# A change to a kernel

A Trainium2 kernel in raw Bass. Each change is traced through the code before it is run; then its result is given, and at the end why.

## The inputs

From the reference program:

~~~python
kernel_name = 'mk_xattn_ffn_d2_seqx_r4_6bf1f6'
~~~

The reference program's inputs, by name, type and shape:

~~~text
x: float32 [16, 128, 512]
ctx_2048: float32 [16, 128, 512]
L0_xattn_Wi: float32 [1536, 16]
L0_xattn_bi: float32 [16]
L0_xattn_Wf: float32 [1536, 16]
L0_xattn_bf: float32 [16]
L0_xattn_ln_scale: float32 [512]
L0_ffn_rms_weight: float32 [512]
L0_ffn_router_w: float32 [512, 8]
L0_ffn_w_gate: float32 [8, 512, 256]
L0_ffn_w_up: float32 [8, 512, 256]
L0_ffn_w_down: float32 [8, 256, 512]
L0_ffn_sw_gate: float32 [512, 256]
L0_ffn_sw_up: float32 [512, 256]
L0_ffn_sw_down: float32 [256, 512]
L1_xattn_q_w: float32 [512, 2048]
L1_xattn_q_b: float32 [2048]
L1_xattn_k_w: float32 [512, 2048]
L1_xattn_k_b: float32 [2048]
L1_xattn_v_w: float32 [512, 2048]
L1_xattn_v_b: float32 [2048]
L1_xattn_ki_w: float32 [512, 2048]
L1_xattn_ki_b: float32 [2048]
L1_xattn_vi_w: float32 [512, 2048]
L1_xattn_vi_b: float32 [2048]
L1_xattn_o_w: float32 [2048, 512]
L1_xattn_o_b: float32 [512]
L1_xattn_nq_s: float32 [2048]
L1_xattn_nkt_s: float32 [2048]
L1_xattn_nki_s: float32 [2048]
L1_ffn_weight: float32 [512, 512]
L1_ffn_bias: float32 [512]
~~~

## The kernel

This version passes the check below. Parts that the changes do not touch are left out, as marked.

~~~python
from contextlib import ExitStack
import numpy as np
import concourse.bass as bass
from concourse import mybir
F32 = mybir.dt.float32
F32R = mybir.dt.float32r
BF16 = mybir.dt.bfloat16
U32 = mybir.dt.uint32
ALU = mybir.AluOpType
ACT = mybir.ActivationFunctionType
AX = mybir.AxisListType.X
P = 128
B, S, D = 16, 128, 512
T = B * S
# ... lines 15 to 17 left out
N = GB * S
H0, DH0 = 16, 32
E, F = 8, 256
FC = F // P
TILES = 2 * T // P + E - 1
# ... lines 23 to 28 left out
        self.eng, self.sem, self.base, self.done, self.i, self.per = eng, sem, 0, 0, 0, 0
# ... lines 30 to 38 left out
class Phase:
# ... lines 40 to 49 left out
    def sb(self, name, shape, dt=F32):
        return self.stack.enter_context(self.nc.sbuf_tensor(f"{self.name}_{name}", shape, dt))
    def sem(self, name):
        self.sems.append(self.nc.alloc_semaphore(name=f"{self.name}_{name}"))
        return self.sems[-1]
    def hold(self, eng, sem):
        eng.sem_inc(sem, 1)
# ... lines 57 to 60 left out
def three_passes(nc, out, lead_l, trail_l, lead_r, trail_r, first, last):
    nc.tensor.matmul(out, lead_l, lead_r, start=first, stop=False)
    nc.tensor.matmul(out, lead_l, trail_r, start=False, stop=False)
    return nc.tensor.matmul(out, trail_l, lead_r, start=False, stop=last)
# ... lines 65 to 101 left out
def gates(nc, K, M, ctx_dram, Wi, bi, Wf, bf):
    with Phase(nc, "gates") as ph:
        sb, sem = ph.sb, ph.sem
# ... lines 105 to 109 left out
        keep = sb("keep", [32, GB, S])
# ... lines 111 to 127 left out
        held_act = sem("held_act")
        block = ph.block()
        ps = K.ps
# ... lines 131 to 156 left out
        def _(act):
# ... lines 158 to 163 left out
            def body(g, first):
                for c in range(C):
                    act.wait_ge(turned, FIRST + g * (2 * C) + c + 1)
                    ph.hold(act, held_act)
                    nc.scalar.activation(M.ctxT[:, c, bass.ds(g * N, N)], ps[:, c, :], ACT.Copy).then_inc(cT_done, 1)
# ... lines 169 to 181 left out
            nc.scalar.activation(M.g[0:32, :], grow[:], ACT.Copy).then_inc(g_lead, 1)
            for kind in range(2):
                act.wait_ge(nat_T, kind + 1)
                nc.scalar.activation(M.nat[:, kind].rearrange("p g b h -> p (g b) h"),
                                     ps[:, kind, :].rearrange("p (n h) -> p n h", h=32)[:, :, 0:H0],
                                     ACT.Copy).then_inc(nat_done, 1)
# ... lines 188 to 190 left out
        def _(dve):
# ... lines 192 to 203 left out
            def decays(g):
                cols = bass.ds(g * N, N)
                dve.wait_ge(sp_done, g + 1)
                nc.vector.tensor_tensor(logf[:], f_min[32:64, :], f_abs[32:64, :], ALU.subtract).then_inc(logf_done, 1)
# ... lines 208 to 234 left out
            nc.vector.tensor_tensor(M.g[32:64, :], grow[:], M.g[0:32, :].bitcast(F32), ALU.subtract).then_inc(g_trail, 1)
# ... lines 236 to 268 left out
def heads(nc, K, M, ctx_dram, ln_scale, blank_dram):
# ... lines 270 to 272 left out
    with Phase(nc, "heads") as ph:
        sb, sem = ph.sb, ph.sem
# ... lines 275 to 298 left out
        held_act, held_pool, held_pe, held_sp, held_dve = (
            sem("held_act"), sem("held_pool"), sem("held_pe"), sem("held_sp"), sem("held_dve"))
# ... lines 301 to 310 left out
        ps = K.ps
# ... lines 312 to 378 left out
        def _(act):
            act.wait_ge(masks, 1)
            act.wait_ge(qz_blank, 1)
            nc.scalar.activation(pick[:], ident2[:], ACT.Copy).then_inc(pick_done, 1)
            def keys(g, c):
                nc.scalar.activation(kT[:, c, :], M.ctxT[:, c, bass.ds(g * N, N)], ACT.Copy).then_inc(kT_done, 1)
            def query(g, h):
                c, j = divmod(h, 4)
                r = slice(32 * j, 32 * j + 32)
                nc.scalar.activation(qz[r, c % 2, j, :], M.xnT[r, c, bass.ds(g * N, N)], ACT.Copy).then_inc(qz_done, 1)
# ... lines 389 to 397 left out
            def pair(g, k):
                act.wait_ge(pv, g * PER + 2 * k + 2)
                if k == 0 and not (isinstance(g, int) and g == 0):
                    act.wait_ge(norm_done, FIRST + g - 1)
                ph.hold(act, held_act)
                nc.scalar.activation(hraw[:, bass.ds(half(g), 1), :, 2 * k:2 * k + 2, :].rearrange("p a b j e -> p (a b) j e"),
                                     ps[:, 2 + k % 2, 0:GB * 2 * (DH0 + 1)].rearrange("p (b j e) -> p b j e", b=GB, j=2),
                                     ACT.Copy).then_inc(h_done, 1)
# ... lines 406 to 409 left out
            def square(g):
                act.wait_ge(centred, g + 1)
                act.wait_ge(res_done, FIRST + g)
                ph.hold(act, held_act)
# ... lines 414 to 417 left out
            def body(g, first):
                for n in range(PER):
                    exp(g, n + 2, first)
                    if n % 2 == 0:
                        if n:
                            pair(g, n // 2 - 1)
                        elif not first:
                            pair(g - 1, PAIRS - 1)
                    if n % 4 == 2:
                        act.wait_ge(qk, g * PAIRS + (n // 4) * 2 + 2)
                        ph.hold(act, held_act)
                        keys(after(g, PER)[0], n // 4)
                    if n or not first:
                        act.wait_ge(qk, g * PAIRS + (n - 1) // 4 * 2 + 2)
                        ph.hold(act, held_act)
# ... lines 433 to 447 left out
            with act.Fori(1, G) as g:
                body(g, False)
            pair(G - 1, PAIRS - 1)
# ... lines 451 to 455 left out
        def _(dve):
            own = Own(dve, own_dve)
            def argument(g, n):
                g1, h = after(g, n)
                dve.wait_ge(gb, g * PER + n + 1)
                nc.vector.tensor_tensor(arg[:, n % 2], M.nat[:, 0, bass.ds(g1, 1), :, h:h + 1].rearrange("p a b h -> p (a b) h")
                                        .broadcast_to([P, GB, S]),
                                        ps[:, n % 2, :].rearrange("p (b s) -> p b s", b=GB),
                                        ALU.subtract).then_inc(arg_done, 1)
# ... lines 465 to 504 left out
            with dve.Fori(1, G) as g:
# ... lines 506 to 537 left out
        def _(pe):
# ... lines 539 to 583 left out
            with pe.Fori(1, G) as g:
# ... lines 585 to 594 left out
def turn(nc, K, ph, block, stage, lead, trail, ctx_dram=None, rms=None, logits=None, router=None, normal=None):
    sb, sem = ph.sb, ph.sem
# ... lines 597 to 603 left out
    loaded_w, own_dve, held, held_act = sem("turn_loaded_w"), sem("turn_own_dve"), sem("turn_held"), sem("turn_held_act")
# ... lines 605 to 610 left out
    ps = K.ps
    @block.sync
    def _(sp):
        if rms is not None:
            sp.dma_start(wcol[:], rms.rearrange("(c p) -> p c", p=P), allow_slow_non_contiguous=True).then_inc(loaded_w, 16)
            sp.dma_start(rw[:], router.rearrange("(c p) e -> p c e", p=P)).then_inc(loaded_w, 16)
            with sp.Fori(0, G // 2) as i:
# ... lines 618 to 631 left out
    def _(dve):
# ... lines 633 to 635 left out
        own = Own(dve, own_dve)
# ... lines 637 to 644 left out
        def stage_rows(i, q):
# ... lines 646 to 649 left out
            for b in range(GB):
                g4 = (i * 2 + q) * GB + b
                ins = nc.vector.tensor_scalar(
                    stage[:, q, b, :], K.x[:, bass.ds(g4, 1), :].rearrange("p a d -> p (a d)"),
                    mv[:, bass.ds(g4, 1), 0:1].rearrange("p a d -> p (a d)"), scale[:, bass.ds(g4, 1)],
                    ALU.subtract, ALU.mult)
            ins.then_inc(staged, 1)
        def body(i, more):
            for q in range(2):
                cols = bass.ds((i * 2 + q) * N, N)
                for c in range(C):
                    dve.wait_ge(lead_done, i * (2 * C) + q * C + c + 1)
                    src = ps[:, c + 4 * q, :] if rms is None else plain[:, q, c, :]
                    nc.vector.tensor_tensor(trail[:, c, cols], src, lead[:, c, cols].bitcast(F32),
                                            ALU.subtract).then_inc(trail_done, 1)
# ... lines 665 to 669 left out
        with dve.Fori(0, G // 2 - 1) as i:
# ... lines 671 to 673 left out
    def _(act):
# ... lines 675 to 679 left out
        with act.Fori(0, G // 2) as i:
            for q in range(2):
                cols = bass.ds((i * 2 + q) * N, N)
                for c in range(C):
                    act.wait_ge(turned, i * (2 * C) + q * C + c + 1)
                    if rms is None:
                        ph.hold(act, held_act)
                        nc.scalar.activation(lead[:, c, cols], ps[:, c + 4 * q, :], ACT.Copy).then_inc(lead_done, 1)
                    else:
# ... lines 689 to 693 left out
                        ph.hold(act, held_act)
                        nc.scalar.activation(lead[:, c, cols], plain[:, q, c, :], ACT.Copy).then_inc(lead_done, 1)
            if rms is not None:
                for q in range(2):
                    act.wait_ge(logit_mm, 2 + i * 2 + q + 1)
                    ph.hold(act, held_act)
# ... lines 700 to 703 left out
    def _(pe):
        pe.sem_inc(logit_mm, 2)
        with pe.Fori(0, G // 2) as i:
# ... lines 707 to 733 left out
def choose(nc, K, R, ph, block, bank, logits):
    sb, sem = ph.sb, ph.sem
# ... lines 736 to 741 left out
    number = sb("number", [P, B, E])
    tile_number = sb("tile_number", [P, TILES + 1, E])
    tile_size = sb("tile_size", [P, E, B])
    before = sb("before", [P, P])
    keep = sb("keep", [P, E, B])
# ... lines 747 to 755 left out
    passed = sb("passed", [P, TILES + 1, E])
    whose = sb("whose", [P, TILES + 1])
# ... lines 758 to 762 left out
    def _(pool):
        iota = lambda t, pattern: nc.gpsimd.iota(t[:], pattern=pattern, base=0, channel_multiplier=0,
                                                 allow_small_or_imprecise_dtypes=True)
        iota(number, [[0, B], [1, E]])
        iota(tile_number, [[1, TILES + 1], [0, E]])
        iota(tile_size, [[0, E], [P, B]])
        nc.gpsimd.memset(keep[:], 1.0).then_inc(blank, 1)
# ... lines 770 to 772 left out
        nc.gpsimd.memset(keep[:, :, 0:1], 0.0).then_inc(numbered, 1)
# ... lines 774 to 778 left out
    def _(dve):
        own = Own(dve, own_dve)
        wide = lambda v: v.unsqueeze(2).broadcast_to([P, B, E])
        own(nc.vector.tensor_reduce(row[:], logits[:], AX, ALU.max))
        nc.vector.tensor_tensor(logits[:], logits[:], wide(row[:]), ALU.subtract).then_inc(shifted, 1)
# ... lines 784 to 795 left out
        for j in range(2):
            ins = nc.vector.tensor_tensor(chosen[:, j], number[:], wide(pos[:, :, j]), ALU.is_equal)
# ... lines 798 to 806 left out
        own(nc.vector.tensor_tensor_scan(flat(incl), flat(keep), flat(count), 0.0, ALU.mult, ALU.add))
        nc.vector.tensor_tensor(excl[:], incl[:], count[:], ALU.subtract)
# ... lines 809 to 811 left out
        own(nc.vector.tensor_tensor(base[:], tiles_incl[:], tiles[:], ALU.subtract))
# ... lines 813 to 824 left out
        own(nc.vector.tensor_tensor(passed[:], tiles_incl[:].unsqueeze(1).broadcast_to([P, TILES + 1, E]),
# ... lines 826 to 829 left out
    def counts(pe):
        pe.wait_ge(both_done, 1)
        pe.wait_ge(numbered, 1)
        flat = both[:].rearrange("p b e -> p (b e)")
        nc.tensor.matmul(counts_of[:, 0], before[:], flat, start=True, stop=True)
        nc.tensor.matmul(counts_of[:, 1], K.ones[:], flat, start=True, stop=True).then_inc(counted, 1)
    return counts, placed, slots_done
SHARED = 2 * C * F + FC * D
def shared_weights(nc, ph, block, raw, weights):
    loaded = ph.sem("shared_loaded")
    @block.gpsimd
    def _(pool):
        for w, at, n in zip(weights, (0, C * F, 2 * C * F), (C * F, C * F, FC * D)):
# ... lines 843 to 845 left out
def shared_expert(nc, K, R, lead, trail, normal, logits, rows_dram, raw):
    CH = SHARED // 512
    UP, DOWN = C * F, 2 * C * F
    with Phase(nc, "shared") as ph:
        sb, sem = ph.sb, ph.sem
        wl = sb("wl", [P, CH * 512], F32R)
        wt = sb("wt", [P, CH * 512], F32R)
        gated = sb("gated", [P, FC, N])
        hid = sb("hid", [P, FC, N])
        hl = sb("hl", [P, 2, FC, N], F32R)
        ht = sb("ht", [P, 2, FC, N], F32R)
        wl_done, wt_done, sorted_rows = sem("wl_done"), sem("wt_done"), sem("sorted_rows")
        gu, silu_done, hid_done, hl_done, ht_done = sem("gu"), sem("silu_done"), sem("hid_done"), sem("hl_done"), sem("ht_done")
        down, acc_done = sem("down"), sem("acc_done")
        block = ph.block()
        ps = K.ps
        @block.scalar
        def _(act):
            for k in range(CH):
                cols = slice(k * 512, (k + 1) * 512)
                nc.scalar.activation(wl[:, cols], raw[:, cols], ACT.Copy).then_inc(wl_done, 1)
        @block.vector
        def _(dve):
            for k in range(CH):
                dve.wait_ge(wl_done, k + 1)
                cols = slice(k * 512, (k + 1) * 512)
                nc.vector.tensor_tensor(wt[:, cols], raw[:, cols], wl[:, cols].bitcast(F32), ALU.subtract
                                        ).then_inc(wt_done, 1)
        counts, placed, slots_done = choose(nc, K, R, ph, block, 7, logits)
# ... lines 875 to 886 left out
        def _(act):
            for u in range(G):
                for f in range(FC):
                    act.wait_ge(gu, 2 * u + f + 1)
                    if u:
                        act.wait_ge(hid_done, 2 * u + f - 1)
                    nc.scalar.activation(gated[:, f, :], ps[:, 2 * f, :], ACT.Silu).then_inc(silu_done, 1)
                for f in range(FC):
                    act.wait_ge(hid_done, 2 * u + f + 1)
                    if u >= 2:
                        act.wait_ge(down, 4 * (u - 1))
                    nc.scalar.activation(hl[:, u % 2, f, :], hid[:, f, :], ACT.Copy).then_inc(hl_done, 1)
        @block.vector
        def _(dve):
            def add(u):
                for b in range(GB):
                    dve.wait_ge(down, 4 * u + b + 1)
                    xb = K.x[:, u * GB + b, :]
                    nc.vector.tensor_tensor(xb, xb, ps[:, 4 + b, :], ALU.add).then_inc(acc_done, 1)
            for u in range(G):
                for f in range(FC):
                    dve.wait_ge(silu_done, 2 * u + f + 1)
                    if u:
                        dve.wait_ge(ht_done, 2 * u)
                    nc.vector.tensor_tensor(hid[:, f, :], gated[:, f, :], ps[:, 2 * f + 1, :],
                                            ALU.mult).then_inc(hid_done, 1)
                for f in range(FC):
                    dve.wait_ge(hl_done, 2 * u + f + 1)
                    dve.wait_ge(hid_done, 2 * u + f + 1)
                    nc.vector.tensor_tensor(ht[:, u % 2, f, :], hid[:, f, :], hl[:, u % 2, f, :].bitcast(F32),
                                            ALU.subtract).then_inc(ht_done, 1)
# ... lines 918 to 921 left out
        def _(pe):
            def up(u):
                cols = slice(u * N, (u + 1) * N)
                for f in range(FC):
                    if u:
                        pe.wait_ge(hid_done, 2 * u + f - 1)
                    for bank, at in ((2 * f, 0), (2 * f + 1, UP)):
                        if u == 0:
                            pe.wait_ge(wt_done, 4 if at else 2)
                        for c in range(C):
                            w = slice(at + c * F + f * P, at + c * F + (f + 1) * P)
                            ins = three_passes(nc, ps[:, bank, :], wl[:, w], wt[:, w], lead[:, c, cols],
                                               trail[:, c, cols], c == 0, c == C - 1)
                    ins.then_inc(gu, 1)
                    if u == 0 and f == 0:
                        counts(pe)
            def down_product(u):
                pe.wait_ge(ht_done, 2 * u + 2)
                for b in range(GB):
# ... lines 941 to 947 left out
                    for f in range(FC):
                        w = slice(DOWN + f * D, DOWN + (f + 1) * D)
                        ins = three_passes(nc, ps[:, 4 + b, :], hl[:, u % 2, f, rows], ht[:, u % 2, f, rows],
                                           wl[:, w], wt[:, w], f == 0, f == FC - 1)
                    ins.then_inc(down, 1)
# ... lines 953 to 957 left out
def routed_experts(nc, K, R, rows_dram, hid_dram, y_dram, rms, weights):
    GU, DN = C * 2 * F, FC * D
    HALF = GU // 2
    FIRST_EXPERTS = E // 2
    DEEP = 4
    ALL_READY = 8
    with Phase(nc, "routed") as ph:
        sb, sem = ph.sb, ph.sem
        w = sb("w", [P, E, 2, GU], F32R)
        wd = w[:].rearrange("p e k n -> p (e k n)")[:, 0:E * 2 * DN].rearrange("p (e k n) -> p e k n", e=E, k=2)
        raw = sb("raw", [P, 2, GU])
        raw_dn = raw[:].rearrange("p k (q n) -> p (k q) n", n=DN)
        rows = sb("rows", [P, DEEP, D])
        h = rows[:, 0:2]
        gated = rows[:, 2].rearrange("p (k n) -> p k n", k=2)
        hid = rows[:, 3].rearrange("p (k n) -> p k n", k=2)
# ... lines 974 to 993 stand in the diff
        ps = K.ps
        def number(t):
            return t[0] * 4 + t[1]
        def move(t, d):
            m = t[1] + d
            return t[0] + m // 4, m % 4
        def pair(t):
            return t[0] * 2 + t[1] // 2
        def counts(t, least):
            return not isinstance(t[0], int) or number(t) >= least
        def slots(eng, slot, skip=0):
            for m in range(skip, 3):
                slot((0, m))
            with eng.Fori(0, (TILES - 3) // 4) as k:
                for m in range(3, 7):
                    slot((k + m // 4, m % 4))
        LAST = ((TILES - 1) // 4, (TILES - 1) % 4)
        def load_gate_up(eng, e, loaded):
            for w_in, where in ((weights[0], 0), (weights[1], F)):
                eng.dma_start(raw[:, e % 2].rearrange("p (c f) -> p c f", f=2 * F)[:, :, where:where + F],
# ... lines 1014 to 1018 left out
        def _(sp):
            def load_rows(t):
                n = number(t)
                if counts(t, 2):
                    sp.wait_ge(turned, n - 1)
                    ph.hold(sp, held_sp)
                sp.dma_start(h[:, t[1] % 2, :], rows_dram[bass.ds(n * P, P), :]).then_inc(h_loaded[t[1] % 2], 16)
            load_rows((0, 0))
            load_gate_up(sp, 0, raw_loaded)
            load_rows((0, 1))
            load_gate_up(sp, 1, raw_loaded)
            for e in range(2, FIRST_EXPERTS):
                sp.wait_ge(ready, e - 1)
                load_gate_up(sp, e, raw_loaded)
            slots(sp, load_rows, skip=2)
# ... lines 1034 to 1044 stand in the diff
                sp.wait_ge(y_done, n + 1)
                ph.hold(sp, held_sp)
                sp.dma_start(y_dram[bass.ds(n * P, P), :], rows[:, m, :]).then_inc(y_stored[m], 16)
            for m in range(DEEP):
                load_ring((0, m))
            store_y((0, 0))
            for m in range(4, 7):
                load_ring((1, m - 4))
                store_y((0, m - 3))
            with sp.Fori(1, TILES // 4) as k:
# ... lines 1055 to 1057 left out
            for m in range(3):
                store_y((TILES // 4, m))
            for m in range(DEEP):
                sp.wait_ge(y_stored[m], (TILES - m + DEEP - 1) // DEEP * 16)
        @block.gpsimd
        def _(pool):
            def cut_by_pool(to, src, n):
# ... lines 1065 to 1068 left out
                for c in cols[:-1]:
                    nc.gpsimd.tensor_tensor(to[:, 1, c], src[:, c], to[:, 0, c].bitcast(F32), ALU.subtract
                                            ).then_inc(own_pool, 1)
                c = cols[-1]
                return n + 2 * len(cols) - 1, nc.gpsimd.tensor_tensor(to[:, 1, c], src[:, c], to[:, 0, c].bitcast(F32),
                                                                       ALU.subtract)
# ... lines 1075 to 1088 left out
            for e in range(4):
                if e % 2 == 0:
                    pool.wait_ge(gu, (e // 2 + 1) * (T // P) + 1)
# ... lines 1092 to 1097 left out
        def _(act):
            act.dma_start(wcol[:], rms.rearrange("(c p) -> p c", p=P), allow_slow_non_contiguous=True).then_inc(col_loaded, 16)
            nc.scalar.activation(K.scrap[:], K.ones[:, 0:1], ACT.Silu)
            def cut_gate_up(e):
                act.wait_ge(raw_loaded[e % 2], (e // 2 + 1) * 32)
                for k in range(2):
                    cols = slice(k * HALF, (k + 1) * HALF)
                    nc.scalar.activation(w[:, e, 0, cols], raw[:, e % 2, cols], ACT.Copy).then_inc(lead_cut, 1)
            def lead_of(t):
                n, par = number(t), t[1] % 2
                act.wait_ge(turned, n + 1)
                if counts(t, 2):
                    act.wait_ge(gu, n - 1)
                ph.hold(act, held_act)
                for c in range(C):
                    ins = nc.scalar.activation(lead[:, par, c, :], ps[:, par, c * P:(c + 1) * P], ACT.Copy,
                                               scale=wcol[:, c:c + 1])
                ins.then_inc(lead_done, 1)
            def silu(t):
                n, par = number(t), t[1] % 2
                act.wait_ge(gu, n + 1)
                if counts(t, 2):
# ... lines 1120 to 1146 stand in the diff
            act.wait_ge(col_loaded, 16)
            lead_of((0, 0))
# ... lines 1149 to 1162 stand in the diff
                if counts(t, DEEP):
# ... lines 1164 to 1179 stand in the diff
                for k in range(2):
                    cols = slice(k * HALF, (k + 1) * HALF)
                    dve.wait_ge(lead_cut, 2 * e + k + 1)
                    ins = nc.vector.tensor_tensor(w[:, e, 1, cols], raw[:, e % 2, cols], w[:, e, 0, cols].bitcast(F32),
                                                  ALU.subtract)
                ins.then_inc(ready, 1)
            def trail_of(t):
                n, par = number(t), t[1] % 2
                dve.wait_ge(lead_done, n + 1)
                for c in range(C):
                    ins = nc.vector.scalar_tensor_tensor(trail[:, par, c, :], ps[:, par, c * P:(c + 1) * P], wcol[:, c:c + 1],
                                                         lead[:, par, c, :].bitcast(F32), ALU.mult, ALU.subtract)
                ins.then_inc(trail_done, 1)
            def hidden(t):
                n, par = number(t), t[1] % 2
                dve.wait_ge(silu_done, n + 1)
                if counts(t, 2):
                    dve.wait_ge(hid_turned, n - 1)
# ... lines 1198 to 1212 stand in the diff
            dve.wait_ge(col_loaded, 16)
            trail_of((0, 0))
# ... lines 1215 to 1221 stand in the diff
                if e == 4:
# ... lines 1223 to 1229 stand in the diff
                return pe.value_load(R.expert[0:1, bass.ds(number(t), 1)], min_val=0, max_val=E - 1)
            def turn_rows(t):
                n, par = number(t), t[1] % 2
                pe.wait_ge(h_loaded[par], pair(t) * 16 + 16)
                if counts(t, 2):
                    pe.wait_ge(trail_done, n - 1)
                for c in range(C):
                    ins = nc.tensor.transpose(ps[:, par, c * P:(c + 1) * P], h[:, par, c * P:(c + 1) * P], K.ident[:])
                ins.then_inc(turned, 1)
            def gate_up(t, e):
                n, par = number(t), t[1] % 2
                pe.wait_ge(ready, e + 1)
                pe.wait_ge(trail_done, n + 1)
                if counts(t, 2):
                    pe.wait_ge(hid_done, n - 1)
                own = lambda k, c: w[:, bass.ds(e, 1), k, c * 2 * F:(c + 1) * 2 * F].rearrange("p a n -> p (a n)")
                for c in range(C):
                    ins = three_passes(nc, ps[:, 2 + par, :], lead[:, par, c, :], trail[:, par, c, :], own(0, c),
                                       own(1, c), c == 0, c == C - 1)
                    if c == 1 and counts(t, 1):
                        turn_hidden(move(t, -1))
                ins.then_inc(gu, 1)
            def turn_hidden(t):
# ... lines 1253 to 1259 stand in the diff
            def down_product(t, e):
                n, m = number(t), t[1]
                if n < ALL_READY:
# ... lines 1263 to 1274 stand in the diff
                e = expert_of(t)
                turn_rows(move(t, 1))
                gate_up(t, e)
            turn_rows((0, 0))
            for m in range(3):
                up_slot((0, m))
            with pe.Fori(0, (TILES - 7) // 4) as k:
                for m in range(3, 7):
                    up_slot((k + m // 4, m % 4))
            for m in range(3, 7):
                t = ((TILES - 7) // 4 + m // 4, m % 4)
                e = expert_of(t)
                if t != LAST:
                    turn_rows(move(t, 1))
                gate_up(t, e)
            for n in range(TILES):
                t = (n // 4, n % 4)
                down_product(t, expert_of(t))
                if n == 1:
                    turn_hidden(LAST)
def combine(nc, K, R, y_dram, L, w_dram):
    RING = 4
    with Phase(nc, "combine") as ph:
# ... lines 1298 to 1306 left out
        ps = K.ps
# ... lines 1308 to 1320 left out
        def _(act):
            act.wait_ge(loaded, 16)
            nc.scalar.activation(size[:], w[:], ACT.Abs, accum_out=rows[:]).then_inc(abs_done, 1)
            for c in range(C):
                act.wait_ge(turned, c + 1)
                nc.scalar.activation(L.ternT[:, c, :], ps[:, c, :], ACT.Copy).then_inc(copied, 1)
# ... lines 1327 to 1339 left out
        def _(dve):
# ... lines 1341 to 1348 left out
            def threes():
                nc.vector.scalar_tensor_tensor(flat(tern), flat(w), edge[:, 0:1], flat(low), ALU.is_gt, ALU.subtract
# ... lines 1351 to 1369 left out
def project(nc, K, name, lead, trail, ctx_dram, w_dram, b_dram, out_dram, rstd, ahead=()):
    W2 = 2 * P
    with Phase(nc, name) as ph:
        sb, sem = ph.sb, ph.sem
# ... lines 1374 to 1384 left out
        held_act, held_sp, ahead_loaded = sem("held_act"), sem("held_sp"), sem("ahead_loaded")
        block = ph.block()
        ps = K.ps
# ... lines 1388 to 1390 left out
        def _(sp):
            def load(pair):
                sp.dma_start(raw[:], w_dram[:, bass.ds(pair * W2, W2)].rearrange("(c p) n -> p c n", p=P)
# ... lines 1394 to 1398 left out
            with sp.Fori(0, H1 // 4) as i:
                for p in range(2):
                    sp.wait_ge(wt_done, (i * 2 + p + 1) * 2)
                    ph.hold(sp, held_sp)
# ... lines 1403 to 1409 left out
        def _(pool):
            def cut(pair, p):
                pool.wait_ge(raw_loaded, (pair + 1) * 16)
# ... lines 1413 to 1417 left out
            with pool.Fori(0, H1 // 4) as i:
                for p in range(2):
                    pool.wait_ge(product, FIRST + i * UN + 8 * p)
                    cut(i * 2 + p + 1, 1 - p)
        @block.scalar
        def _(act):
# ... lines 1424 to 1426 left out
            for k in range(2):
                nc.scalar.activation(halves(k)(wl[:, 0]), halves(k)(raw[:]), ACT.Copy).then_inc(wl_done, 1)
            act.wait_ge(bias_loaded, 16)
            with act.Fori(0, H1 // 4) as i:
                for n in range(UN):
# ... lines 1432 to 1436 left out
                    ph.hold(act, held_act)
# ... lines 1438 to 1440 left out
                    ph.hold(act, held_act)
# ... lines 1442 to 1452 left out
        def _(dve):
            for first in (acc_done,):
                dve.sem_inc(first, FIRST)
            def cut(pair, p):
                for k in range(2):
                    dve.wait_ge(wl_done, pair * 2 + k + 1)
                    nc.vector.tensor_tensor(halves(k)(wt[:, p]), halves(k)(raw[:]), halves(k)(wl[:, p]).bitcast(F32),
                                            ALU.subtract).then_inc(wt_done, 1)
            cut(0, 0)
            dve.wait_ge(blank, 1)
            with dve.Fori(0, H1 // 4) as i:
                for n in range(UN):
# ... lines 1465 to 1469 left out
                    if n % 8 == 1:
                        p = n // 8
                        dve.wait_ge(product, FIRST + i * UN + 8 * p)
                        cut(i * 2 + p + 1, 1 - p)
# ... lines 1474 to 1476 left out
        def _(pe):
# ... lines 1478 to 1480 left out
            with pe.Fori(0, H1 // 4) as i:
                for n in range(UN):
# ... lines 1483 to 1489 left out
                    for c in range(C):
                        ins = three_passes(nc, ps[:, n % 8, :], wl[:, p, c, w], wt[:, p, c, w], lead[:, c, cols],
# ... lines 1492 to 1498 left out
def values(nc, K, lead, trail, w_dram, v_dram):
    with Phase(nc, "values") as ph:
        sb, sem = ph.sb, ph.sem
# ... lines 1502 to 1511 left out
        ps = K.ps
        QUADS = H1 // 4
        @block.sync
        def _(sp):
# ... lines 1516 to 1522 left out
            with sp.Fori(0, QUADS // 2) as i:
                for p in range(2):
                    sp.wait_ge(wt_done, (i * 2 + p + 1) * C)
                    ph.hold(sp, held_sp)
# ... lines 1527 to 1538 left out
        def _(pool):
            def cut(quad, p):
# ... lines 1541 to 1544 left out
            with pool.Fori(0, QUADS // 2) as i:
                for p in range(2):
                    pool.wait_ge(product, FIRST + i * 2 * B + B * p)
                    cut(i * 2 + p + 1, 1 - p)
# ... lines 1549 to 1551 left out
        def _(act):
            for first in (even_done,):
                act.sem_inc(first, FIRST)
            for c in range(C):
                act.wait_ge(first_loaded[c], 16)
                nc.scalar.activation(wl[:, 0, c, :], raw[:, c, :], ACT.Copy).then_inc(wl_done, 1)
            with act.Fori(0, QUADS // 2) as i:
                for n in range(2 * B):
                    p, b = divmod(n, B)
                    if b % 2 == 0:
# ... lines 1562 to 1564 left out
                        nc.scalar.activation(slot(b)(out), ps[:, n % 8, :].rearrange("p (h e) -> p h e", h=4),
                                             ACT.Copy).then_inc(even_done, 1)
            row_stats.root(act)
        @block.vector
        def _(dve):
            for first in (odd_done,):
                dve.sem_inc(first, FIRST)
            def cut(quad, p, c):
                dve.wait_ge(wl_done, quad * C + c + 1)
                nc.vector.tensor_tensor(wt[:, p, c, :], raw[:, c, :], wl[:, p, c, :].bitcast(F32),
                                        ALU.subtract).then_inc(wt_done, 1)
            for c in range(C):
                cut(0, 0, c)
            with dve.Fori(0, QUADS // 2) as i:
                for n in range(2 * B):
                    p, b = divmod(n, B)
                    if b % 2 == 1:
# ... lines 1582 to 1588 left out
                        if b in (3, 5, 7, 9):
                            cut(i * 2 + p + 1, 1 - p, (b - 3) // 2)
            row_stats.deviations(dve)
        @block.tensor
        def _(pe):
            for first in (product,):
                pe.sem_inc(first, FIRST)
            with pe.Fori(0, QUADS // 2) as i:
                for n in range(2 * B):
# ... lines 1598 to 1602 left out
                    for c in range(C):
                        ins = three_passes(nc, ps[:, n % 8, :], lead[:, c, rows], trail[:, c, rows], wl[:, p, c, :],
# ... lines 1605 to 1617 left out
def attend(nc, K, A, q_dram, k_dram, v_dram, rq, rk):
    QUADS = H1 // 4
    IT = G * QUADS
    with Phase(nc, "attend") as ph:
        sb, sem = ph.sb, ph.sem
# ... lines 1623 to 1642 left out
        own_dve, row_done, held_sp, held_act = sem("own_dve"), sem("row_done"), sem("held_sp"), sem("held_act")
# ... lines 1644 to 1647 left out
        def blocks(eng, body):
            body(0, 0, True, False)
            body(1, 1, False, False)
            with eng.Fori(1, IT // 2 - 1) as i:
# ... lines 1652 to 1657 left out
        ps = K.ps
        @block.sync
        def _(sp):
# ... lines 1661 to 1676 left out
            with sp.Fori(1, IT) as it:
                for what, j in (("qk", 0), ("qk", 1), ("qk", 2), ("v", 0), ("qk", 3), ("v", 1), ("v", 2), ("v", 3)):
                    if what == "qk":
                        sp.wait_ge(scores, (it - 1) * 4 + j + 1)
                        ph.hold(sp, held_sp)
                        load_qk(it, j)
                    else:
                        sp.wait_ge(mixed, (it - 1) * 4 + j + 1)
                        ph.hold(sp, held_sp)
                        load_v(it, j)
        @block.gpsimd
        def _(pool):
            with pool.Fori(0, G) as g:
# ... lines 1690 to 1693 left out
        def _(act):
            for first in (exp_done, probT_done,):
                act.sem_inc(first, FIRST)
            for i in range(QUADS):
                at = slice(i * 4, i * 4 + 4)
                nc.scalar.activation(wol[:, at, :], A.raw[:, at, :], ACT.Copy).then_inc(wol_done, 1)
            for g in range(G):
                act.wait_ge(spread, g + 1)
                nc.scalar.activation(rkb[:, g * N:(g + 1) * N], ps[:, g, :], ACT.Copy).then_inc(rkb_done, 1)
            nc.scalar.activation(K.scrap[:], K.ones[:, 0:1], ACT.Exp)
            def softmax(it, j):
                n, g = it * 4 + j, group(it)
                act.wait_ge(max_done, n + 1)
                ph.hold(act, held_act)
# ... lines 1708 to 1712 left out
            def turned(it, j):
                act.wait_ge(prob_T, it * 4 + j + 1)
                nc.scalar.activation(probT[:, j % 2, :], ps[:, 2 + j % 2, :], ACT.Copy).then_inc(probT_done, 1)
            def head(it, par, j):
                act.wait_ge(mixed, it * 4 + j + 1)
                ph.hold(act, held_act)
# ... lines 1719 to 1738 left out
        def _(dve):
# ... lines 1740 to 1742 left out
            for i in range(QUADS):
                dve.wait_ge(wol_done, i + 1)
                at = slice(i * 4, i * 4 + 4)
                nc.vector.tensor_tensor(wot[:, at, :], A.raw[:, at, :], wol[:, at, :].bitcast(F32), ALU.subtract
# ... lines 1747 to 1771 left out
            def rest(it, par, j):
                dve.wait_ge(ol_done, it * 4 + j + 1)
                nc.vector.scalar_tensor_tensor(ot[:, par, j, :], ps[:, 4 + j % 2, :], vbias[:, bass.ds(quad_of(it) * 4 + j, 1)],
                                               ol[:, par, j, :].bitcast(F32), ALU.add, ALU.subtract).then_inc(ot_done, 1)
# ... lines 1776 to 1820 left out
        def _(pe):
# ... lines 1822 to 1856 left out
            def output(it, par, b):
# ... lines 1858 to 1864 left out
                for j in range(4):
                    w = bass.ds(quad_of(it) * 4 + j, 1)
                    ins = three_passes(nc, ps[:, 6 + b % 2, :], ol[:, par, j, rows], ot[:, par, j, rows],
# ... lines 1868 to 1888 left out
def ternary(nc, K, L, b_dram, out):
    with Phase(nc, "ternary") as ph:
        sb, sem = ph.sb, ph.sem
# ... lines 1892 to 1897 left out
        ps = K.ps
        all_turned = turn(nc, K, ph, block, stage, lead, trail)
        @block.sync
        def _(sp):
            sp.dma_start(bias[:], b_dram.partition_broadcast(P)).then_inc(loaded, 16)
            with sp.Fori(0, G - 1) as g:
# ... lines 1904 to 1911 left out
        def _(pool):
            pool.wait_ge(loaded, 16)
            all_turned(pool)
            with pool.Fori(0, G) as g:
# ... lines 1916 to 1919 left out
        def _(dve):
            with dve.Fori(0, G) as g:
# ... lines 1922 to 1940 left out
    pass
class Kept:
    pass
def operands(ph):
    return ph.sb("lead", [P, C, T], F32R), ph.sb("trail", [P, C, T], F32R)
def two_layers(nc, a, out):
    q_dram = nc.dram_tensor("q_heads", [H1, P, T], F32).ap()
    k_dram = nc.dram_tensor("k_heads", [H1, P, T], F32).ap()
# ... lines 1949 to 1955 stand in the diff
        K.x = kept("x_kept", [P, B, D])
        K.ident, K.ones = kept("ident", [P, P]), kept("ones", [P, P])
        K.eps5, K.eps6 = kept("eps5", [P, 1]), kept("eps6", [P, 1])
        K.scrap = kept("scrap", [P, 1])
        rq, rk = kept("rq", [P, B]), kept("rk", [P, B])
        K.ps = stack.enter_context(nc.psum_tensor("banks", [P, 8, 512], F32))
        R = Routing()
        R.weight = kept("weight", [P, 2, B])
        R.slot = stack.enter_context(nc.sbuf_tensor("slot", [P, 2, B], U32))
        R.expert = stack.enter_context(nc.sbuf_tensor("expert", [P, TILES + 1], U32))
# ... lines 1966 to 1974 left out
        with Phase(nc, "of_x1") as ph:
# ... lines 1976 to 1978 left out
            with Phase(nc, "turn_x1") as sub:
                block = sub.block()
                shared_weights(nc, sub, block, raw, [a[f"L0_ffn_sw_{n}"] for n in ("gate", "up", "down")])
# ... lines 1982 to 1984 left out
        routed_experts(nc, K, R, rows_dram, hid_dram, y_dram, a["L0_ffn_rms_weight"],
                       [a[f"L0_ffn_w_{n}"] for n in ("gate", "up", "down")])
# ... lines 1987 to 2003 left out
def kernel(**inputs):
# ... lines 2005 to 2008 left out
    for name in _INS:
        v = np.ascontiguousarray(inputs[name])
        arrays[f"in_{name}"] = v
        args[name] = nc.dram_tensor(f"in_{name}", v.shape, mybir.dt.from_np(v.dtype), kind="ExternalInput").ap()
    out = nc.dram_tensor("out", (B, S, D), F32, kind="ExternalOutput").ap()
    two_layers(nc, args, out)
    return run_bass_kernel_spmd(nc, [arrays], core_ids=[0]).results[0]["out"]
~~~

## The check

Each version is built for the chip and then run in the instruction-level simulator with its race detector on. The run must end, and the outputs must be finite and agree with the reference within bounds. A version can fail by a data race, a semaphore race, a deadlock, NaN or inf, wrong values, a read of memory that it has not written, or a refusal by the build. The simulator fills memory that was never written with NaN and refuses most reads of bytes that still belong to an earlier tile.

## Change 1, to the kernel above

~~~diff
--- before.py
+++ after.py
@@ -974,20 +974,22 @@
         wcol = sb("wcol", [P, C])
         lead = sb("lead", [P, 2, C, P], F32R)
         trail = sb("trail", [P, 2, C, P], F32R)
-        cut = sb("cut", [P, 2, 2, FC, P], F32R)
-        ring = sb("ring", [P, DEEP, 2, FC, P], F32R)
+        hidT = sb("hidT", [P, 2, F])
+        ring = sb("ring", [P, DEEP, F])
+        hl = sb("hl", [P, 2, FC, P], F32R)
+        ht = sb("ht", [P, 2, FC, P], F32R)
         raw_loaded = [sem("raw_loaded0"), sem("raw_loaded1")]
         late_loaded = [sem("late_loaded0"), sem("late_loaded1")]
         dn_loaded = [sem(f"dn_loaded{k}") for k in range(4)]
         h_loaded = [sem("h_loaded0"), sem("h_loaded1")]
-        cut_stored = [sem("cut_stored0"), sem("cut_stored1")]
+        hidT_stored = [sem("hidT_stored0"), sem("hidT_stored1")]
         ring_loaded = [sem(f"ring_loaded{k}") for k in range(DEEP)]
         y_stored = [sem(f"y_stored{k}") for k in range(DEEP)]
         col_loaded, lead_cut, ready, own_pool = sem("col_loaded"), sem("lead_cut"), sem("ready"), sem("own_pool")
         dn_lead, dn_ready = sem("dn_lead"), sem("dn_ready")
         turned, lead_done, trail_done = sem("turned"), sem("lead_done"), sem("trail_done")
-        gu, silu_done, hid_done, hid_turned, hl_done, ht_done = (
-            sem("gu"), sem("silu_done"), sem("hid_done"), sem("hid_turned"), sem("hl_done"), sem("ht_done"))
+        gu, silu_done, hid_done, hid_turned, hidT_done, hl_done, ht_done = (
+            sem("gu"), sem("silu_done"), sem("hid_done"), sem("hid_turned"), sem("hidT_done"), sem("hl_done"), sem("ht_done"))
         down, y_done = sem("down"), sem("y_done")
         held_act, held_sp = sem("held_act"), sem("held_sp")
         block = ph.block()
@@ -1034,11 +1036,11 @@
             def load_ring(t):
                 n, m = number(t), t[1]
                 if counts(t, DEEP):
-                    sp.wait_ge(down, n - DEEP + 1)
+                    sp.wait_ge(ht_done, n - DEEP + 1)
                     ph.hold(sp, held_sp)
-                sp.wait_ge(cut_stored[m % 2], pair(t) * 16 + 16)
+                sp.wait_ge(hidT_stored[m % 2], pair(t) * 16 + 16)
                 ph.hold(sp, held_sp)
-                sp.dma_start(ring[:, m].rearrange("p k f s -> p (k f s)").bitcast(F32),
+                sp.dma_start(ring[:, m],
                              hid_dram[bass.ds(n, 1)].rearrange("n p f -> p (n f)")).then_inc(ring_loaded[m], 16)
             def store_y(t):
                 n, m = number(t), t[1]
@@ -1120,27 +1122,26 @@
                     act.wait_ge(hid_done, n - 1)
                 ph.hold(act, held_act)
                 nc.scalar.activation(gated[:, par, :], ps[:, 2 + par, 0:F], ACT.Silu).then_inc(silu_done, 1)
-            def hidden_lead(t):
+            def keep_hidden(t):
                 n, par = number(t), t[1] % 2
                 act.wait_ge(hid_turned, n + 1)
                 if counts(t, 2):
-                    act.wait_ge(cut_stored[par], pair(t) * 16)
+                    act.wait_ge(hidT_stored[par], pair(t) * 16)
                 ph.hold(act, held_act)
-                nc.scalar.activation(cut[:, par, 0], ps[:, 4 + par, 0:F].rearrange("p (f s) -> p f s", f=FC),
-                                     ACT.Copy).then_inc(hl_done, 1)
-            def store_cut(t):
+                nc.scalar.activation(hidT[:, par], ps[:, 4 + par, 0:F], ACT.Copy).then_inc(hidT_done, 1)
+            def store_hidden(t):
                 n, par = number(t), t[1] % 2
-                act.wait_ge(ht_done, n + 1)
+                act.wait_ge(hidT_done, n + 1)
                 ph.hold(act, held_act)
-                act.dma_start(hid_dram[bass.ds(n, 1)].rearrange("n p f -> p (n f)"),
-                              cut[:, par].rearrange("p k f s -> p (k f s)").bitcast(F32)).then_inc(cut_stored[par], 16)
+                act.dma_start(hid_dram[bass.ds(n, 1)].rearrange("n p f -> p (n f)"), hidT[:, par]
+                              ).then_inc(hidT_stored[par], 16)
             def slot(t):
                 if counts(t, 1):
                     lead_of(t)
                 if counts(t, 3):
-                    store_cut(move(t, -3))
+                    store_hidden(move(t, -3))
                 if counts(t, 2):
-                    hidden_lead(move(t, -2))
+                    keep_hidden(move(t, -2))
                 if counts(t, 1):
                     silu(move(t, -1))
             cut_gate_up(0)
@@ -1149,14 +1150,21 @@
             for e in range(1, FIRST_EXPERTS):
                 cut_gate_up(e)
             slots(act, slot)
-            store_cut(move(LAST, -2))
-            hidden_lead(move(LAST, -1))
+            store_hidden(move(LAST, -2))
+            keep_hidden(move(LAST, -1))
             silu(LAST)
-            store_cut(move(LAST, -1))
+            store_hidden(move(LAST, -1))
             act.wait_ge(gu, TILES)
             for e in range(4, E):
                 act.wait_ge(dn_loaded[e % 4], 32)
                 nc.scalar.activation(wd[:, e, 0], raw_dn[:, e % 4], ACT.Copy).then_inc(dn_lead, 1)
+            def hidden_lead(t):
+                n, m = number(t), t[1]
+                act.wait_ge(ring_loaded[m], t[0] * 16 + 16)
+                if counts(t, 2):
+                    act.wait_ge(down, n - 1)
+                ph.hold(act, held_act)
+                nc.scalar.activation(hl[:, m % 2].rearrange("p f s -> p (f s)"), ring[:, m], ACT.Copy).then_inc(hl_done, 1)
             def keep(t):
                 n, m = number(t), t[1]
                 act.wait_ge(down, n + 1)
@@ -1164,16 +1172,23 @@
                     act.wait_ge(y_stored[m], t[0] * 16)
                 ph.hold(act, held_act)
                 nc.scalar.activation(rows[:, m, :], ps[:, (6 + m) % 8, :], ACT.Copy).then_inc(y_done, 1)
-            def keep_slot(t):
-                keep(t)
-                if t == (0, 3):
-                    hidden_lead(LAST)
-                    store_cut(LAST)
+            hidden_lead((0, 0))
+            hidden_lead((0, 1))
             for m in range(7):
-                keep_slot((m // 4, m % 4))
-            with act.Fori(1, TILES // 4) as k:
+                keep((m // 4, m % 4))
+                hidden_lead(move((m // 4, m % 4), 2))
+                if m == 3:
+                    keep_hidden(LAST)
+                    store_hidden(LAST)
+            with act.Fori(1, (TILES - 3) // 4) as k:
                 for m in range(3, 7):
                     keep((k + m // 4, m % 4))
+                    hidden_lead(move((k + m // 4, m % 4), 2))
+            for n in range(TILES // 4 * 4 - 1, TILES):
+                t = (n // 4, n % 4)
+                keep(t)
+                if n + 2 < TILES:
+                    hidden_lead(move(t, 2))
         @block.vector
         def _(dve):
             def cut_gate_up(e):
@@ -1198,15 +1213,16 @@
                 nc.vector.tensor_tensor(hid[:, par, :], gated[:, par, :], ps[:, 2 + par, F:2 * F], ALU.mult
                                         ).then_inc(hid_done, 1)
             def hidden_trail(t):
-                n, par = number(t), t[1] % 2
+                n, m = number(t), t[1]
                 dve.wait_ge(hl_done, n + 1)
-                nc.vector.tensor_tensor(cut[:, par, 1], ps[:, 4 + par, 0:F].rearrange("p (f s) -> p f s", f=FC),
-                                        cut[:, par, 0].bitcast(F32), ALU.subtract).then_inc(ht_done, 1)
+                if counts(t, 2):
+                    dve.wait_ge(down, n - 1)
+                nc.vector.tensor_tensor(ht[:, m % 2].rearrange("p f s -> p (f s)"), ring[:, m],
+                                        hl[:, m % 2].rearrange("p f s -> p (f s)").bitcast(F32), ALU.subtract
+                                        ).then_inc(ht_done, 1)
             def slot(t):
                 if counts(t, 1):
                     trail_of(t)
-                if counts(t, 2):
-                    hidden_trail(move(t, -2))
                 if counts(t, 1):
                     hidden(move(t, -1))
             cut_gate_up(0)
@@ -1215,7 +1231,6 @@
             for e in range(1, FIRST_EXPERTS):
                 cut_gate_up(e)
             slots(dve, slot)
-            hidden_trail(move(LAST, -1))
             hidden(LAST)
             for e in range(4, E):
                 dve.wait_ge(dn_lead, e - 3)
@@ -1223,7 +1238,11 @@
                     dve.wait_ge(dn_ready, 4)
                 nc.vector.tensor_tensor(wd[:, e, 1], raw_dn[:, e % 4], wd[:, e, 0].bitcast(F32), ALU.subtract
                                         ).then_inc(dn_ready, 1)
-            hidden_trail(LAST)
+            for m in range(3):
+                hidden_trail((0, m))
+            with dve.Fori(0, (TILES - 3) // 4) as k:
+                for m in range(3, 7):
+                    hidden_trail((k + m // 4, m % 4))
         @block.tensor
         def _(pe):
             def expert_of(t):
@@ -1253,7 +1272,7 @@
                 n, par = number(t), t[1] % 2
                 pe.wait_ge(hid_done, n + 1)
                 if counts(t, 2):
-                    pe.wait_ge(ht_done, n - 1)
+                    pe.wait_ge(hidT_done, n - 1)
                 for f in range(FC):
                     ins = nc.tensor.transpose(ps[:, 4 + par, f * P:(f + 1) * P], hid[:, par, f * P:(f + 1) * P], K.ident[:])
                 ins.then_inc(hid_turned, 1)
@@ -1263,12 +1282,12 @@
                     pe.wait_ge(dn_ready, e + 1)
                 elif n == ALL_READY:
                     pe.wait_ge(dn_ready, E)
-                pe.wait_ge(ring_loaded[m], t[0] * 16 + 16)
+                pe.wait_ge(ht_done, n + 1)
                 if counts(t, DEEP):
                     pe.wait_ge(y_done, n - DEEP + 1)
                 own = lambda k, f: wd[:, bass.ds(e, 1), k, f * D:(f + 1) * D].rearrange("p a n -> p (a n)")
                 for f in range(FC):
-                    ins = three_passes(nc, ps[:, (6 + m) % 8, :], ring[:, m, 0, f, :], ring[:, m, 1, f, :], own(0, f),
+                    ins = three_passes(nc, ps[:, (6 + m) % 8, :], hl[:, m % 2, f, :], ht[:, m % 2, f, :], own(0, f),
                                        own(1, f), f == 0, f == FC - 1)
                 ins.then_inc(down, 1)
             def up_slot(t):
@@ -1949,7 +1968,7 @@
     v_dram = nc.dram_tensor("v_heads", [H1, S, B, DH1], F32).ap()
     rows_dram = nc.dram_tensor("sorted_rows", [(TILES + 1) * P, D], F32).ap()
     y_dram = nc.dram_tensor("sorted_y", [TILES * P, D], F32).ap()
-    hid_dram = nc.dram_tensor("sorted_hidden", [TILES, P, 2 * F], F32).ap()
+    hid_dram = nc.dram_tensor("sorted_hidden", [TILES, P, F], F32).ap()
     with ExitStack() as stack:
         kept = lambda name, shape: stack.enter_context(nc.sbuf_tensor(name, shape, F32))
         K = Kept()
~~~

### Trace

**Step 1. The hunks, in order.**
- Allocations: `cut` (F32R) and the F32R `ring` go. In come `hidT` [P,2,F], `ring` [P,DEEP,F], and `hl`, `ht` [P,2,FC,P] F32R. `cut_stored` becomes `hidT_stored`, and `hidT_done` is new.
- SP `load_ring`: the slot guard moves from `down` to `ht_done`, and the source wait moves to `hidT_stored`. The DMA is now F wide.
- ACT slots: `keep_hidden` copies PSUM bank 4+par into `hidT`, and `store_hidden` sends it to DRAM.
- ACT tail: new `hidden_lead` (ring to `hl`), and new keep loops with the bounds `range(7)`, `Fori(1, (TILES - 3) // 4)` and `range(TILES // 4 * 4 - 1, TILES)`.
- DVE: `hidden_trail` leaves the slots and runs after the down cuts, from `ring` and `hl` into `ht`.
- PE: `turn_hidden` waits on `hidT_done`. `down_product` waits on `ht_done` and reads `hl` and `ht`.
- `hid_dram` shrinks to [TILES,P,F].

**Step 2. Constants and space.** With B=16 and S=128, T=2048, so `TILES = 2 * T // P + E - 1` = 32+8-1 = 39. `LAST` = (9,2), tile 38. Per partition the old buffers took 4 KiB + 8 KiB. The new ones take 2+4+2+2 = 10 KiB, so space shrinks.

**Step 3. SP and the ring.** Can `load_ring(4)` overwrite slot 0 too early? The readers of `ring[:, m]` are ACT `hidden_lead` and DVE `hidden_trail`. The load waits `ht_done >= n - DEEP + 1` = 1. `hidden_trail(0)` itself waited `hl_done >= 1`, so both reads are finished. The widths agree: 256 floats on each side. The source wait for tile 4 is `hidT_stored[0] >= pair*16+16` = 48, the third even store. That closes.

**Step 4. `hidT` and banks 4 and 5.** `keep_hidden(n)` waits `hid_turned >= n+1`, then `hidT_stored[par] >= pair(t)*16`, so the earlier store from that half has landed. `turn_hidden(n)` waits `hidT_done >= n-1`, which covers the copy of tile n-2 from the same bank. DVE no longer reads those banks, so dropping its wait there loses nothing. `store_hidden(n)` waits `hidT_done >= n+1` before the DMA reads. All three orders hold.

**Step 5. `hl` and `ht`.** `hidden_lead(n)` overwrites `hl[:, m % 2]` after `down >= n-1`, meaning product n-2 has finished. That product waited `ht_done >= n-1`, so the DVE read of the old `hl` is covered as well. `hidden_trail(n)` has the same `down` wait for `ht`. `down_product(n)` waits `ht_done >= n+1`, which implies `hl_done`. Its operands are F32R tiles in SBUF written by ACT and DVE, [P,128] per f, and the output banks 6, 7, 0, 1 are unchanged. No fault is found in these operands.

**Step 6. First trips of the tail: is there a cycle?** ACT runs `hidden_lead(0)` and `hidden_lead(1)`, needing `ring_loaded[0]` and `[1]` at 16; SP issues loads 0 to 3 first. DVE then makes `ht` 0 and 1, and PE products 0 and 1 run, followed by `turn_hidden(LAST)`, which needs `hid_done` 39 and `hidT_done` 37. Both are reached before the tail.
`keep(0)` gets `down >= 1`, and `hidden_lead(2)` needs `down >= 1`. `keep(2)` is followed by `hidden_lead(4)`, which needs load 4. SP issues load 4 after `store_y(0)`, which needs `y_done` 1, already given. `hidden_lead(5)` needs load 5, behind `store_y(1)`, which needs `y_done` 2. At m=3, `keep_hidden(LAST)` needs `hid_turned` 39, which PE gives after product 1. `keep(3)` writes `rows[:, 3]`, whose bytes `hid` used; `down >= 4` follows that transpose in the PE's in-order completion. The start moves.

**Step 7. The ACT loop bounds.** How far does the loop reach? The convention for `Fori` shows in passing lines. `slots` runs tiles 0 to 2, then `Fori(0, 9)` with m=3..6; with an exclusive end this covers 3..38, exactly 39 tiles. PE has `Fori(0, (TILES-7)//4)` = `Fori(0, 8)`, covering 3..34, then an explicit 35..38. So the end is exclusive.

The new ACT code is `with act.Fori(1, (TILES - 3) // 4) as k:`, that is `Fori(1, 9)`, k=1..8.
- k=1: keep 7, 8, 9, 10, with leads 9, 10, 11, 12.
- k=5: keep 23..26, with leads 25..28.
- k=8: keep 35, 36, 37, 38, with leads 37, 38, 39, 40.

The loop already keeps every tile up to 38, and its unconditional `hidden_lead(move(..., 2))` asks for tiles 39 and 40, which do not exist. The trailing `for n in range(TILES // 4 * 4 - 1, TILES)` then starts at 35 and would keep 35..38 a second time.

**Step 8. What happens at tile 39.** At k=8, m=5, `keep(37)` is followed by `hidden_lead` of (8+1, 7 % 4). `move((9,1), 2)` gives m=3 and t=(9,3), so n=39. It waits `ring_loaded[3] >= 9*16+16` = 160. Slot 3 is loaded by tiles 3, 7, ..., 35: nine loads, 144.
Could SP issue a tenth? The prefix loads tiles 0..6. The body of `Fori(1, TILES // 4)` (lines 1055 to 1057) is left out, so its loads cannot be read directly. Eight trips of four loads would give 7..38, and the three stores printed after the loop match that pacing (32 stores in the loop, 4 before, 3 after). A tile 39 load would index `hid_dram[39]` in a [39,...] tensor and need a store of tile 39 that no code makes: its `hidT_stored[1]` wait would be `pair`=19, 19*16+16 = 320, while odd tiles 1..37 give 19 stores, 304. So even an extra load would never be released.

**Step 9. Consequence.** ACT stands at that wait before `keep(38)`. `y_done` stops at 38, so SP's `store_y` of tile 38, which needs 39, waits as well. PE and DVE finish tile 38: `hidden_lead(38)` was given after `keep(36)`, and its ring slot 2 reached 160. Nobody can then advance `ring_loaded[3]`.

**Step 10. Other places.** DVE `hidden_trail` runs 0..2 and `Fori(0, 9)`, covering 3..38, which is right. The duplicate keeps 35..38 would wait on `down` values already reached, but are never arrived at. No race was found on the way to tile 39.

**Step 11. Weighing.** The unreachable wait is met on every schedule, and nothing found precedes it. The forecast is a hang on ACT at `hidden_lead` for tile 39, with SP behind it.

Verdict before the run: it deadlocks (chance of passing: 3 in 100).

### Result

The version deadlocked.

~~~text
DeadlockException: Deadlock detected!
simulate(): machine quiescent with 5 timeline(s) still parked — deadlock:
  The program has branches, so an instruction said to be still to come may never run.
  Core 0: ACT is stuck at I-6540 (EventSemaphore, just before kernel.py:1167): routed_ring_loaded3 (Sem115) is 144 and must be >= 160. Everything found on this core that adds to it has run; SP I-6028 (DMACopy, kernel.py:1043) is the last in program order.
  Core 0: SP is stuck at I-6133 (EventSemaphore, just before kernel.py:1049): routed_y_done (Sem137) is 38 and must be >= 39. ACT I-6509 (Activation, kernel.py:1174) adds 1 on each pass of its loop, and ACT is stuck in that loop at I-6540; 7 more instructions would add to it.
  Core 0: DVE is stuck at I-9350 (EventSemaphore): barrier_Pool_Activation_PE_DVE_SP_release (Sem97) is 0 and must be >= 1. PL I-9355 (EventSemaphore, just before kernel.py:48) would add 4, but comes 1 instruction after I-9354, where PL is stuck; 9 more instructions would add to it.
  Core 0: PL is stuck at I-9354 (EventSemaphore, just before kernel.py:48): barrier_Pool_Activation_PE_DVE_SP_gather (Sem96) is 2 and must be >= 4. ACT I-9345 (Drain, just after kernel.py:1174) would add 1, but comes 24 instructions after I-6540, where ACT is stuck; 37 more instructions would add to it.
  ... the rest is left out
~~~

## Trying a fix

Steps 7 to 9 found this fault: ACT's `routed_ring_loaded3` stands at 144 and needs 160, the wait for nonexistent tile 39; SP's `routed_y_done` stands at 38 and needs 39. The loop must stop after keeping tile 34, where the trailing range starts at 35.

~~~diff
--- before.py
+++ after.py
@@ -1181,5 +1181,5 @@
                     keep_hidden(LAST)
                     store_hidden(LAST)
-            with act.Fori(1, (TILES - 3) // 4) as k:
+            with act.Fori(1, (TILES - 7) // 4) as k:
                 for m in range(3, 7):
                     keep((k + m // 4, m % 4))
~~~

With TILES at 39 the loop becomes `Fori(1, 8)`: it keeps tiles 7 to 34 and leads 9 to 36. The trailing code keeps 35 to 38 and leads 37 and 38, so every tile is served once. No buffer or other engine's count changes. The remaining risk is a race or wrong value that the deadlock hid, or one resting on left-out lines; the orders traced for `hl`, `ht`, `hidT` and `ring` make that small. Chance of passing: 91 in 100.

The patched version passed the check.

The run confirms that ending the ACT loop at k = 7 removes the deadlock and that no second fault hid behind it in the simulator; the patched version was not run on a chip. The patch cures the fault: no lead names tile 39, and the tail keeps 35 to 38 once. It gives up nothing of the change, adds no order, and no other printed loop shows the slip.

## Why change 1 failed

The rule is that every wait of a lookahead must find its load, so where the lookahead is unconditional the last tile of the loop plus the lookahead has to stay below `TILES`. The end of `Fori` is exclusive, as `slots` shows by covering tiles 3 to 38 with nine trips from 0.

Before the change the ACT loop `with act.Fori(1, TILES // 4) as k:` also made eight trips, but it held only `keep`, so reaching tile 38 was right. The change added the lookahead and a tail, yet left the trip count as it was.

By the code's own arithmetic a chip would wait at the same semaphore for ever (not run).

The trace in hindsight. The forecast of a deadlock was right. Step 7 decided it by running the new bound out to k = 8 and setting the tail loop beside it; steps 8 and 9 turned this into the two waits that the message prints. Step 8 rested partly on the left-out body of SP's `Fori(1, TILES // 4)` loop, inferring loads of tiles 7 to 38; the message settles that doubt with 144 and no adder left to run. The clearances in steps 3 to 6 fit the pass of the patched version, which keeps those lines, though a pass settles nothing about the chip.

To carry over. When a change splits a loop into prefix, `Fori` and tail with a lookahead inside, list the last trip's indices with the lookahead added, check that each awaited load exists, and check that the tail starts where the loop ends.
